# A change to a kernel

A Trainium2 kernel in raw Bass. Each change is traced through the code before it is run; then its result is given, and at the end why.

## The inputs

From the reference program:

~~~python
kernel_name = 'mk_macaron_d1_jaxref_r8_33ab12'
_drawn_inputs = setup_inputs
def setup_inputs(seed: int=0):
    np.random.seed(seed)
    _w = jnp.asarray
    def _L0_attn_setup():
        import jax, jax.numpy as jnp
        import numpy as np
        B, N, D = (4, 512, 128)
        EPS = 1e-05
        key = jax.random.key(seed)
        kx, kq, kk, kv, ka, kg, ko = jax.random.split(key, 7)
        s = D ** (-0.5)
        return {'x': jax.random.normal(kx, (B, N, D), dtype=jnp.float32), 'gamma': jnp.ones((D,), dtype=jnp.float32), 'wq': jax.random.normal(kq, (D, D), dtype=jnp.float32) * s, 'wk': jax.random.normal(kk, (D, D), dtype=jnp.float32) * s, 'wv': jax.random.normal(kv, (D, D), dtype=jnp.float32) * s, 'wa': jax.random.normal(ka, (D, 2 * D), dtype=jnp.float32) * s, 'wg': jax.random.normal(kg, (D, D), dtype=jnp.float32) * s, 'wo': jax.random.normal(ko, (D, D), dtype=jnp.float32) * s}
    _L0_attn_in = _L0_attn_setup()
    def _L0_ffn_setup():
        import jax, jax.numpy as jnp
        import numpy as np
        BLOCK = 16
        _GRID = jnp.array([0.0, 0.5, 1.0, 1.5, 2.0, 3.0, 4.0, 6.0], dtype=jnp.float32)
        _MID = jnp.array([0.25, 0.75, 1.25, 1.75, 2.5, 3.5, 5.0], dtype=jnp.float32)
        def fp4_quant_dequant(x):
            shape = x.shape
            xb = x.reshape(shape[:-1] + (shape[-1] // BLOCK, BLOCK))
            scale = jnp.max(jnp.abs(xb), axis=-1, keepdims=True) / 6.0
            scale = jnp.maximum(scale, jnp.float32(1e-12))
            xn = xb / scale
            idx = jnp.searchsorted(_MID, jnp.abs(xn))
            q = _GRID[idx] * jnp.sign(xn) * scale
            return q.reshape(shape)
        def fp4_linear(x, w):
            xq = fp4_quant_dequant(x)
            wq = fp4_quant_dequant(w)
            return jnp.einsum('bsk,nk->bsn', xq, wq)
        key = jax.random.key(seed)
        k1, k2, k3, k4 = jax.random.split(key, 4)
        H, I = (128, 352)
        x = jax.random.normal(k1, (4, 512, H), dtype=jnp.float32)
        w_gate = jax.random.normal(k2, (I, H), dtype=jnp.float32) * 0.02
        w_up = jax.random.normal(k3, (I, H), dtype=jnp.float32) * 0.02
        w_down = jax.random.normal(k4, (H, I), dtype=jnp.float32) * 0.02
        return {'x': x, 'w_gate': w_gate, 'w_up': w_up, 'w_down': w_down}
    _L0_ffn_in = _L0_ffn_setup()
    _d = {'L0_attn_x': _L0_attn_in['x'], 'L0_attn_gamma': _L0_attn_in['gamma'], 'L0_attn_wq': _L0_attn_in['wq'], 'L0_attn_wk': _L0_attn_in['wk'], 'L0_attn_wv': _L0_attn_in['wv'], 'L0_attn_wa': _L0_attn_in['wa'], 'L0_attn_wg': _L0_attn_in['wg'], 'L0_attn_wo': _L0_attn_in['wo'], 'L0_ffn_w_gate': _L0_ffn_in['w_gate'], 'L0_ffn_w_up': _L0_ffn_in['w_up'], 'L0_ffn_w_down': _L0_ffn_in['w_down']}
    _x0 = _d['L0_attn_x']
    _d['L0_attn_x'] = jax.random.normal(jax.random.fold_in(jax.random.key(seed), 1), (8, 256, 128), dtype=_x0.dtype)
    del _x0
    return _d
def setup_inputs(seed=0):
    import zlib
    import numpy as np
    out = dict(_drawn_inputs(seed))
    spreads = {'L0_attn_gamma': (1.0, 0.2)}
    factors = {'L0_ffn_w_gate': 4.936, 'L0_ffn_w_up': 4.626, 'L0_ffn_w_down': 4.722}
    for name, (base, spread) in spreads.items():
        noise = np.random.default_rng([zlib.crc32(name.encode()), seed]).standard_normal(out[name].shape)
        drawn = base * np.exp(spread * noise) if base else spread * noise
        out[name] = jnp.asarray(drawn.astype(out[name].dtype))
    for name, factor in factors.items():
        out[name] = (out[name] * factor).astype(out[name].dtype)
    return out
~~~

## The kernel

This version passes the check below. Parts that the changes do not touch are left out, as marked.

~~~python
from contextlib import ExitStack
import concourse.bass as bass
import numpy as np
from concourse import mybir
ALU = mybir.AluOpType
ACT = mybir.ActivationFunctionType
AX = mybir.AxisListType
F32 = mybir.dt.float32
BF16 = mybir.dt.bfloat16
P = 128
BANK = 512
BLOCK = 16
EPS = 1e-5
SIXTH = float(np.float32(1.0 / 6.0))
SCALE_MIN = 1e-12
TIE_DOWN = 1.0 + 2.0 ** -22
SQUARE_SCALE = float(2.0 ** 11 / np.sqrt(6.0))
MAGIC = float(2 ** 15 * round(4.0 / 3.0 * 2 ** 22 / 2 ** 15))
TO_INTEGER = float(1.5 * 2 ** 23)
TINY = 1e-18
def wait(eng, sem, value):
    if isinstance(value, int) and value <= 0:
        return
    eng.wait_ge(sem, value)
def macaron(nc, x, gamma, wq, wk, wv, wa, wg, wo, w_gate, w_up, w_down, out):
    B, N, D = x.shape
    I = w_gate.shape[0]
    assert D == P and N == 2 * P
    TILES = B * N // P
    PAIRS = TILES // 2
    XB = 2 * D // BLOCK
    HB = 2 * I // BLOCK
    PD = 2 * D
    PI = 2 * I
    CH = [(c, min(P, I - c)) for c in range(0, I, P)]
    NCH = len(CH)
    GU_COLS = 2 * NCH * D
    W_COLS = GU_COLS + I
    REST = CH[-1][1]
    LOADS = 4
    TL = TILES // LOADS
    CHUNK = BANK
    CHUNKS = B * N // CHUNK
    SEQS = CHUNK // N
    CHUNK_TILES = CHUNK // P
    x_v = x.rearrange("b (s p) d -> p (b s) d", p=P)
    out_v = out.rearrange("b (s p) d -> p (b s) d", p=P)
    with ExitStack() as ctx:
        def sb(name, shape, dt=F32):
            return ctx.enter_context(nc.sbuf_tensor(name, shape, dt))
        def sem(name):
            return ctx.enter_context(nc.semaphore(name))
        psum = ctx.enter_context(nc.psum_tensor("psum", [P, 8, BANK], F32))
        x_tok = sb("x_tok", [P, TILES, D])
        ident = sb("ident", [P, P])
        minus_half = sb("minus_half", [P, TILES])
        half_pi = sb("half_pi", [P, 1])
        warm = sb("warm", [P, 1])
        tiny = sb("tiny", [P, 1])
        zeros = sb("zeros", [P, CHUNK])
        w_raw = sb("w_raw", [P, W_COLS])
        w_amax = sb("w_amax", [P, W_COLS // BLOCK])
        w_nscale = sb("w_nscale", [P, W_COLS // BLOCK])
        w_inv = sb("w_inv", [P, W_COLS // BLOCK])
        w_sq = sb("w_sq", [P, W_COLS], BF16)
        w_round = sb("w_round", [P, W_COLS])
# ... lines 67 to 91 left out
        silu = sb("silu", [P, 2, 2, I])
        hid = sb("hid", [P, 2, PI])
        h_amax = sb("h_amax", [P, 2, HB])
        h_nscale = sb("h_nscale", [P, 2, HB])
        h_inv = sb("h_inv", [P, 2, HB])
        h_val = sb("h_val", [P, 2, PI])
        h_sq = sb("h_sq", [P, 2, PI], BF16)
        h_round = sb("h_round", [P, 2, PI])
        h_fp4 = sb("h_fp4", [P, 2, PI])
        h_T = sb("h_T", [P, 2, 2, NCH, P])
        L = B * N
# ... lines 103 to 121 left out
        GATE, UP, XT, HT, DOWN = 0, 2, 4, 5, 7
        A_RI, A_QK, A_VG = (0, 3), (1, 5), (2, 6)
        A_XT = 4
        A_OUT = (5, 6, 7, 5)
# ... lines 126 to 176 left out
        h_scaled = sem("h_scaled")
        h_inverse = sem("h_inverse")
        h_valued = sem("h_valued")
        h_squared = sem("h_squared")
        h_added = sem("h_added")
        h_rounded = sem("h_rounded")
        h_fp4ed = sem("h_fp4ed")
        h_turned = sem("h_turned")
        h_T_ready = sem("h_T_ready")
        down_ready = sem("down_ready")
# ... lines 187 to 225 left out
        attn_added = sem("attn_added")
        def wait_apart(eng, sem, value):
            eng.wait_ge(consts, 1)
            eng.wait_ge(sem, value)
        def there(k):
            return not isinstance(k, int) or 0 <= k < PAIRS
        def steps(eng, first, step):
            for k in range(2):
                step(first + k, k, k)
            with eng.Fori((first + 2) // 2, (first + PAIRS - 2) // 2) as j:
                for s in range(2):
                    step(2 * j + s, 2 * j + (s - first), s)
            for k in range(PAIRS - 2, PAIRS + 2):
                step(first + k, k, k % 2)
        def blocks(ap, n):
            return ap.rearrange("p (b k) -> p b k", k=BLOCK)
        def spread(ap, n):
            return ap.unsqueeze(2).to_broadcast([P, n, BLOCK])
        block = ctx.enter_context(nc.Block())
        @block.sync
        def _(sp):
            for n in range(LOADS):
                sp.dma_start(x_tok[:, n * TL:(n + 1) * TL, :], x_v[:, n * TL:(n + 1) * TL, :]).then_inc(x_in[n], 16)
                if n == 0:
                    sp.dma_start(w_raw[:, NCH * D:(2 * NCH - 1) * D].rearrange("p (c k) -> p c k", k=D),
                                 w_up[0:(NCH - 1) * P, :].rearrange("(c p) k -> p c k", p=P)).then_inc(w_in, 16)
                    sp.dma_start(w_raw[0:REST, (2 * NCH - 1) * D:2 * NCH * D], w_up[(NCH - 1) * P:I, :]).then_inc(w_in, 16)
            sp.dma_start(gamma_col[:, :], gamma.rearrange("(p o) -> p o", o=1)).then_inc(gamma_in, 16)
            for n, w in enumerate((wq, wk, wv, wg)):
                sp.dma_start(proj_raw[:, 2 + n, :], w).then_inc(proj_in, 16)
            sp.dma_start(proj_raw[:, 0:2, :], wa.rearrange("k (c n) -> k c n", c=2)).then_inc(proj_in, 16)
            sp.dma_start(wo_sb[:, :], wo).then_inc(proj_in, 16)
            with sp.Fori(0, PAIRS) as i:
                sp.wait_ge(ffn_added, PAIRS + 3 + i)
                sp.dma_start(out_v[:, bass.ds(2 * i, 2), :], x_tok[:, bass.ds(2 * i, 2), :]).then_inc(out_done, 16)
            sp.wait_ge(out_done, 16 * PAIRS)
        @block.tensor
        def _(pe):
            def turn_x(i, slot):
                pe.wait_ge(x_fp4ed, i + 1)
                wait(pe, x_T_ready, i)
                for t in range(2):
                    mm = nc.tensor.transpose(psum[:, XT, t * P:(t + 1) * P],
                                             x_fp4[:, slot, t * D:(t + 1) * D], ident[:, :])
                mm.then_inc(x_turned, 1)
            def gate_up_mm(i, slot, t):
                if t == 0:
                    pe.wait_ge(x_T_ready, i + 1)
                    wait(pe, hid_ready, i)
                nc.tensor.matmul(psum[:, GATE + t, 0:I], x_T[:, slot, t * P:(t + 1) * P], gate_T[:, :],
                                 start=True, stop=True)
                nc.tensor.matmul(psum[:, UP + t, 0:I], x_T[:, slot, t * P:(t + 1) * P], up_T[:, :],
                                 start=True, stop=True).then_inc(gate_up, 1)
            def turn_h(i, slot):
                pe.wait_ge(h_fp4ed, i + 1)
                pe.wait_ge(h_T_ready, i + 1)
                for t in range(2):
                    for c, (at, n) in enumerate(CH):
                        mm = nc.tensor.transpose(psum[0:n, HT + t, c * P:(c + 1) * P],
                                                 h_fp4[:, slot, t * I + at:t * I + at + n], ident[:, :])
                mm.then_inc(h_turned, 1)
            def down_mm(i, slot):
                pe.wait_ge(h_T_ready, i + 2)
                pe.wait_ge(ffn_added, i + 2)
                for t in range(2):
                    for c, (at, n) in enumerate(CH):
                        mm = nc.tensor.matmul(psum[:, DOWN, t * D:(t + 1) * D],
                                              h_T[0:n, slot, t, c, :], down_T[0:n, c, :],
                                              start=(c == 0), stop=(c == NCH - 1))
                mm.then_inc(down_ready, 1)
            def ffn(first):
                def step(i, k, slot):
                    if there(k + 1):
                        turn_x(i + 1, 1 - slot)
                    if there(k - 2):
                        turn_h(i - 2, slot)
                    if there(k + 1):
                        gate_up_mm(i + 1, 1 - slot, 0)
                    if there(k - 2):
                        down_mm(i - 2, slot)
                    if there(k + 1):
                        gate_up_mm(i + 1, 1 - slot, 1)
                    if first > 0 and isinstance(k, int) and k == 1:
                        pe.wait_ge(attn_added, CHUNKS)
                    if first == 0 and isinstance(k, int) and k == PAIRS - 2:
                        turn_a(0, 0)
                    if first == 0 and isinstance(k, int) and k == PAIRS - 1:
                        pe.wait_ge(proj_ready, 1)
                        project(0, 0)
                    if first == 0 and isinstance(k, int) and k == PAIRS:
                        turn_a(1, 1)
                turn_x(first, 0)
                if first == 0:
                    pe.wait_ge(w_ready, 2)
                else:
                    pe.wait_ge(kv_ready, PAIRS)
                    pe.wait_ge(q_gate_ready, PAIRS)
                for t in range(2):
                    gate_up_mm(first, 0, t)
                if first == 0:
                    turn_down_weights()
                    pe.wait_ge(w_ready, 4)
                    pe.wait_ge(ht_pad, 1)
                else:
                    project_out(CHUNKS - 1)
                steps(pe, first, step)
            def turn_down_weights():
                pe.wait_ge(w_fp4ed, 2)
                for c, (at, n) in enumerate(CH):
                    mm = nc.tensor.transpose(psum[0:n, DOWN, c * P:(c + 1) * P],
                                             w_raw[:, GU_COLS + at:GU_COLS + at + n], ident[:, :])
                mm.then_inc(w_turned, 1)
            def turn_a(i, slot):
                pe.wait_ge(a_normed, 2 * i + 2)
                wait(pe, a_T_ready, i)
                for t in range(2):
                    at = (2 * i + t) * D
                    mm = nc.tensor.transpose(psum[:, A_XT, t * P:(t + 1) * P], a_norm[:, at:at + D], ident[:, :])
                mm.then_inc(a_turned, 1)
            def project(i, slot):
                pe.wait_ge(a_T_ready, i + 1)
                if i == 0:
                    pe.wait_ge(hid_ready, PAIRS)
                wait(pe, a_squared, i - 1)
                wait(pe, y_half_ready, i - 1)
                wait(pe, gate_ready, i - 1)
                wait(pe, kv_ready, i - 1)
                for bank, half, w in ((A_RI, 0, 0), (A_RI, 1, 1), (A_QK, 0, 2), (A_QK, 1, 3), (A_VG, 0, 4), (A_VG, 1, 5)):
                    mm = nc.tensor.matmul(psum[:, bank[slot], half * N:(half + 1) * N], proj_w[:, w, :],
                                          a_T[:, slot, :], start=True, stop=True)
                mm.then_inc(projected, 1)
            def project_out(c):
                pe.wait_ge(y_ready, c + 1)
                wait(pe, attn_added, c - 2)
                for t in range(CHUNK_TILES):
                    at = c * CHUNK + t * P
                    mm = nc.tensor.matmul(psum[:, A_OUT[c], t * D:(t + 1) * D], y_out[:, at:at + P], wo_sb[:, :],
                                          start=True, stop=True)
                mm.then_inc(attn_out, 1)
            pe.wait_ge(ident_ready, 1)
            pe.wait_ge(w_fp4ed, 1)
            for m in range(2):
                for c, (at, n) in enumerate(CH):
                    mm = nc.tensor.transpose(psum[:, GATE + m, at:at + n],
                                             w_raw[0:n, (m * NCH + c) * D:(m * NCH + c + 1) * D], ident[0:n, 0:n])
                mm.then_inc(w_turned, 1)
            ffn(0)
            pe.wait_ge(h_T_ready, PAIRS + 1)
            for i in range(1, PAIRS):
                project(i, i % 2)
                if i == 1:
                    turn_a(2, 0)
                if i + 2 < PAIRS:
                    turn_a(i + 2, i % 2)
            pe.wait_ge(kv_ready, PAIRS)
            pe.wait_ge(gate_ready, PAIRS)
            for c in range(CHUNKS - 1):
                project_out(c)
            ffn(PAIRS)
        @block.scalar
        def _(act):
            def square_weights(n, a, b):
                act.wait_ge(w_valued, n)
                nc.scalar.activation(w_sq[:, a:b], w_raw[:, a:b], ACT.Square, scale=SQUARE_SCALE).then_inc(w_squared, 1)
            def turned_weights():
                act.wait_ge(w_turned, 1)
                nc.scalar.copy(gate_T[:, :], psum[:, GATE, 0:I]).then_inc(w_ready, 1)
                act.wait_ge(w_turned, 2)
                nc.scalar.copy(up_T[:, :], psum[:, GATE + 1, 0:I]).then_inc(w_ready, 1)
            def down_weights():
                act.wait_ge(w_turned, 3)
                nc.scalar.copy(down_T[:, 0:NCH - 1, :], psum[:, DOWN, 0:(NCH - 1) * P].rearrange("p (c n) -> p c n", n=D)
                               ).then_inc(w_ready, 1)
                nc.scalar.copy(down_T[0:REST, NCH - 1, :], psum[0:REST, DOWN, (NCH - 1) * P:NCH * P]).then_inc(w_ready, 1)
            def copy_a(i, slot):
                act.wait_ge(a_turned, i + 1)
                wait(act, projected, i - 1)
                nc.scalar.copy(a_T[:, slot, :], psum[:, A_XT, 0:PD]).then_inc(a_T_ready, 1)
            def take(i, slot):
                act.wait_ge(projected, i + 1)
                wait(act, kv_ready, i - 1)
                wait(act, q_gate_ready, i - 1)
                wait(act, radius2_ready, i - 1)
                nc.scalar.copy(qk[:, slot, :, :].rearrange("p h n -> p (h n)"), psum[:, A_QK[slot], :]).then_inc(qk_copied, 1)
                nc.scalar.activation(a_sq[:, slot, :, :].rearrange("p h n -> p (h n)"), psum[:, A_RI[slot], :],
                                     ACT.Square).then_inc(a_squared, 1)
                nc.scalar.activation(gate[:, slot, :], psum[:, A_VG[slot], N:2 * N], ACT.Silu).then_inc(gate_ready, 1)
            def norm_x(i, k, slot, first):
                if slot == 0:
                    wait_apart(act, norm_ready, k + 2 if first == 0 else k + 2 + 2 * (CHUNKS + PAIRS))
                for t in range(2):
                    at = bass.ds(2 * k + t, 1)
                    nc.scalar.activation(x_norm[:, slot, t * D:(t + 1) * D], x_tok[:, at, :].rearrange("p a b -> p (a b)"),
                                         ACT.Identity, scale=norm_scale[:, at], bias=norm_shift[:, at]
                                         ).then_inc(x_normed, 1)
            def square_x(i, slot):
                act.wait_ge(x_valued, i + 1)
                nc.scalar.activation(x_sq[:, slot, :], x_val[:, slot, :], ACT.Square,
                                     scale=SQUARE_SCALE).then_inc(x_squared, 1)
            def copy_x(i, slot):
                act.wait_ge(x_turned, i + 1)
                wait(act, gate_up, 2 * i - 2)
                nc.scalar.copy(x_T[:, slot, :], xT_ps).then_inc(x_T_ready, 1)
            def silu_gate(i, slot):
                act.wait_ge(gate_up, 2 * i + 2)
                nc.scalar.activation(silu[:, slot, :, :], gate_ps, ACT.Silu).then_inc(silu_ready, 1)
            def square_h(i, slot):
                act.wait_ge(h_valued, i + 1)
                nc.scalar.activation(h_sq[:, slot, :], h_val[:, slot, :], ACT.Square,
                                     scale=SQUARE_SCALE).then_inc(h_squared, 1)
            def copy_h(i, slot):
                act.wait_ge(h_turned, i + 3)
                act.wait_ge(down_ready, i + 1)
                nc.scalar.copy(h_T[:, slot, :, :, :].rearrange("p t c k -> p t (c k)"), hT_ps).then_inc(h_T_ready, 1)
            def ffn(first):
                def step(i, k, slot):
                    if there(k + 2):
                        norm_x(i + 2, k + 2, slot, first)
                    if there(k + 1):
                        copy_x(i + 1, 1 - slot)
                    if there(k - 1):
                        square_h(i - 1, 1 - slot)
                    if there(k - 2):
                        copy_h(i - 2, slot)
                    if there(k + 2):
                        square_x(i + 2, slot)
                    if there(k + 1):
                        silu_gate(i + 1, 1 - slot)
                    if first == 0 and isinstance(k, int) and k == PAIRS - 2:
                        copy_a(0, 0)
                    if first == 0 and isinstance(k, int) and k == PAIRS:
                        take(0, 0)
                        copy_a(1, 1)
                norm_x(first, 0, 0, first)
                norm_x(first + 1, 1, 1, first)
                if first == 0:
                    square_weights(1, 0, GU_COLS)
                square_x(first, 0)
                square_x(first + 1, 1)
                if first == 0:
                    turned_weights()
                copy_x(first, 0)
                if first == 0:
                    square_weights(2, GU_COLS, W_COLS)
                silu_gate(first, 0)
                if first == 0:
                    down_weights()
                steps(act, first, step)
# ... lines 474 to 488 left out
            for s in range(2):
                take(PAIRS - 2 + s, s)
            for c in range(CHUNKS):
                act.wait_ge(radius2_ready, 2 * c + 2)
                r = radius[:, bass.ds(c * CHUNK, CHUNK)]
                nc.scalar.activation(r, r, ACT.Sqrt).then_inc(radius_ready, 1)
            act.wait_ge(consts, 4)
            for c in range(CHUNKS):
                at = bass.ds(c * CHUNK, CHUNK)
                act.wait_ge(denom_ready, c + 1)
                nc.scalar.activation(recip[:, at], denom[:, at], ACT.Ln, bias=tiny[:, 0:1]).then_inc(log_ready, 1)
            for c in range(CHUNKS):
                at = bass.ds(c * CHUNK, CHUNK)
                act.wait_ge(log_ready, c + 1)
                nc.scalar.activation(recip[:, at], recip[:, at], ACT.Exp, scale=-1.0).then_inc(recip_ready, 1)
            for c in range(CHUNKS):
                at = bass.ds(c * CHUNK, CHUNK)
                act.wait_ge(tangent_ready, c + 1)
                nc.scalar.activation(turns[:, at], tangent[:, at], ACT.Arctan, scale=-2.0).then_inc(atan_ready, 1)
                act.wait_ge(denom_ready, c + 1)
                nc.scalar.activation(radius[:, at], radius[:, at], ACT.Tanh, scale=0.5).then_inc(tanh_ready, 1)
            nc.scalar.activation(warm[:, :], half_pi[:, :], ACT.Silu)
            for c in range(CHUNKS):
                at = bass.ds(c * CHUNK, CHUNK)
                act.wait_ge(frac_ready, c + 1)
                nc.scalar.activation(cosine[:, at], turns[:, at], ACT.Abs).then_inc(abs_ready, 1)
# ... lines 515 to 518 left out
            ffn(PAIRS)
        @block.gpsimd
        def _(pool):
            def layer_norm_scale(c, first):
                n = CHUNK_TILES
                at = slice(c * n, (c + 1) * n)
                count = c + 1 if first == 0 else CHUNKS + PAIRS + c + 1
                turned = c + 1 if first == 0 else CHUNKS + c + 1
                pool.wait_ge(varied, turned * n)
                nc.gpsimd.tensor_scalar(norm_sq[:, at], mean_var[:, at, 1], EPS, None, ALU.add).then_inc(norm_squared, 1)
                nc.gpsimd.tensor_scalar(norm_shift[:, at], mean_var[:, at, 0], -1.0, None, ALU.mult).then_inc(mean_turned, 1)
                pool.wait_ge(norm_squared, count)
                nc.gpsimd.tensor_tensor(norm_scale[:, at], norm_sq[:, at], minus_half[:, 0:n], ALU.pow).then_inc(norm_ready, 1)
                pool.wait_ge(mean_turned, turned)
                pool.wait_ge(norm_ready, 2 * count - 1)
                nc.gpsimd.tensor_tensor(norm_shift[:, at], norm_shift[:, at], norm_scale[:, at], ALU.mult
                                        ).then_inc(norm_ready, 1)
            def value_x(i, slot):
                pool.wait_ge(x_inverse, i + 1)
                nc.gpsimd.tensor_tensor(blocks(x_val[:, slot, :], XB), blocks(x_norm[:, slot, :], XB),
                                        spread(x_inv[:, slot, :], XB), ALU.mult).then_inc(x_valued, 1)
            def fp4_x(i, slot):
                pool.wait_ge(x_rounded, i + 1)
                wait(pool, x_turned, i - 1)
                nc.gpsimd.tensor_tensor(blocks(x_fp4[:, slot, :], XB), blocks(x_round[:, slot, :], XB),
                                        spread(x_nscale[:, slot, :], XB), ALU.mult).then_inc(x_fp4ed, 1)
            def value_h(i, slot):
                pool.wait_ge(h_inverse, i + 1)
                nc.gpsimd.tensor_tensor(blocks(h_val[:, slot, :], HB), blocks(hid[:, slot, :], HB),
                                        spread(h_inv[:, slot, :], HB), ALU.mult).then_inc(h_valued, 1)
            def fp4_h(i, slot):
                pool.wait_ge(h_rounded, i + 1)
                pool.wait_ge(h_turned, i + 1)
                nc.gpsimd.tensor_tensor(blocks(h_fp4[:, slot, :], HB), blocks(h_round[:, slot, :], HB),
                                        spread(h_nscale[:, slot, :], HB), ALU.mult).then_inc(h_fp4ed, 1)
            def attn_norm_scale(i, slot, varied):
                at = bass.ds(2 * i, 2)
                wait_apart(pool, pair_varied[0], varied)
                wait_apart(pool, pair_varied[1], varied)
                nc.gpsimd.tensor_scalar(pair_sq[:, slot, :], pair_mean_var[:, slot, :, 1], D + EPS, EPS * EPS,
                                        ALU.mult, ALU.add).then_inc(norm_squared, 1)
                nc.gpsimd.tensor_copy(mean[:, at], pair_mean_var[:, slot, :, 0]).then_inc(norm_ready, 1)
                pool.wait_ge(norm_squared, i + (CHUNKS + 1))
                nc.gpsimd.tensor_tensor(norm_scale[:, at], pair_sq[:, slot, :], minus_half[:, 0:2], ALU.pow
                                        ).then_inc(norm_ready, 1)
            def ffn(first):
                def step(i, k, slot):
                    if there(k + 2):
                        value_x(i + 2, slot)
                    if there(k):
                        value_h(i, slot)
                    if there(k + 2):
                        fp4_x(i + 2, slot)
                    if there(k - 1):
                        fp4_h(i - 1, 1 - slot)
                    if there(k - 2) and first == 0:
                        attn_norm_scale(i - 2, slot, i + 1)
                    if first > 0 and isinstance(k, int) and k == 0:
                        layer_norm_scale(CHUNKS - 1, PAIRS)
                for s in range(2):
                    value_x(first + s, s)
                for s in range(2):
                    fp4_x(first + s, s)
                if first > 0:
                    layer_norm_scale(CHUNKS - 2, PAIRS)
                else:
                    for c in range(1, CHUNKS):
                        layer_norm_scale(c, 0)
                    pool.wait_ge(gamma_in, 16)
                    nc.gpsimd.tensor_scalar(gamma_s[:, :], gamma_col[:, :], float(np.float32(np.sqrt(D))), None, ALU.mult
                                            ).then_inc(gamma_ready, 1)
                steps(pool, first, step)
            nc.gpsimd.memset(warm[:, :], 0.0).then_inc(warm_zero, 1)
            nc.gpsimd.memset(ident[:, :], 0.0).then_inc(ident_zero, 1)
            nc.gpsimd.memset(minus_half[:, :], -0.5).then_inc(consts, 1)
            nc.gpsimd.memset(half_pi[:, :], float(np.pi / 2)).then_inc(consts, 1)
            nc.gpsimd.memset(tiny[:, :], TINY).then_inc(consts, 1)
            nc.gpsimd.memset(zeros[:, :], 0.0).then_inc(consts, 1)
            pool.wait_ge(ident_zero, 1)
            nc.gpsimd.affine_select(out=ident[:, :], in_=ident[:, :], compare_op=ALU.not_equal, fill=1.0,
                                    base=0, pattern=[[-1, P]], channel_multiplier=1).then_inc(ident_ready, 1)
            pool.wait_ge(consts, 1)
            layer_norm_scale(0, 0)
            ffn(0)
            def attn_products(i, slot):
                at = bass.ds(i * N, N)
                pool.wait_ge(a_squared, i + 1)
                nc.gpsimd.tensor_tensor(radius[:, at], a_sq[:, slot, 0, :], a_sq[:, slot, 1, :], ALU.add
                                        ).then_inc(radius2_ready, 1)
                pool.wait_ge(qk_copied, i + 1)
                pool.wait_ge(gate_ready, i + 1)
                nc.gpsimd.tensor_tensor(q_gate[:, at], qk[:, slot, 0, :], gate[:, slot, :], ALU.mult
                                        ).then_inc(q_gate_ready, 1)
            with pool.Fori(0, PAIRS // 2) as j:
                i = 2 * j
                for s in range(2):
                    attn_products(i + s, s)
            for c in range(CHUNKS):
                at = bass.ds(c * CHUNK, CHUNK)
                pool.wait_ge(recip_ready, c + 1)
                pool.wait_ge(y_half_ready, 2 * c + 2)
                nc.gpsimd.tensor_tensor(y_half[:, at], y_half[:, at], recip[:, at], ALU.mult).then_inc(t0_ready, 1)
            for c in range(CHUNKS):
                at = bass.ds(c * CHUNK, CHUNK)
                pool.wait_ge(atan_ready, c + 1)
                nc.gpsimd.tensor_scalar(turns[:, at], turns[:, at], float(1.0 / np.pi), 0.0, ALU.mult, ALU.add
                                        ).then_inc(turn_ready, 1)
            def turn_kv(c):
                at = bass.ds(c * CHUNK, CHUNK)
                pool.wait_ge(sin_ready, c + 1)
                nc.gpsimd.tensor_tensor(y_half[:, at], kv[:, at], sine[:, at], ALU.mult).then_inc(kv_turned, 1)
                pool.wait_ge(cos_ready, c + 1)
                nc.gpsimd.tensor_tensor(denom[:, at], kv[:, at], cosine[:, at], ALU.mult).then_inc(kv_turned, 1)
            def sine_back(c):
                at = bass.ds(c * CHUNK, CHUNK)
                pool.wait_ge(scanned, 2 * c + 1)
                nc.gpsimd.tensor_tensor(y_half[:, at], sine[:, at], tangent[:, at], ALU.mult).then_inc(sin_back, 1)
            turn_kv(0)
            for c in range(CHUNKS):
                if c + 1 < CHUNKS:
                    turn_kv(c + 1)
                sine_back(c)
                if c > 1:
                    layer_norm_scale(c - 2, PAIRS)
            ffn(PAIRS)
        @block.vector
        def _(dve):
            dve.sem_inc(h_T_ready, 1)
            dve.sem_inc(pair_stated[0], 2)
            dve.sem_inc(pair_stated[1], 2)
            dve.sem_inc(pair_varied[0], 2)
            dve.sem_inc(pair_varied[1], 2)
            dve.sem_inc(ffn_added, 2)
            dve.sem_inc(down_ready, 2)
            dve.sem_inc(h_turned, 2)
            nc.vector.memset(psum[REST:P, HT:HT + 2, (NCH - 1) * P:NCH * P], 0.0).then_inc(ht_pad, 1)
            nc.vector.memset(w_raw[REST:P, (NCH - 1) * D:NCH * D], 0.0).then_inc(w_pad, 1)
            nc.vector.memset(w_raw[REST:P, (2 * NCH - 1) * D:2 * NCH * D], 0.0).then_inc(w_pad, 1)
            def chunk_stats(c, done):
                wait(dve, varied, (done - 1) * CHUNK_TILES)
                for t in range(CHUNK_TILES):
                    nc.vector.bn_stats(stats[:, t, :], x_tok[:, c * CHUNK_TILES + t, :]).then_inc(stated, 1)
                for t in range(CHUNK_TILES):
                    dve.wait_ge(stated, (done - 1) * CHUNK_TILES + t + 1)
                    nc.vector.bn_aggr(mean_var[:, c * CHUNK_TILES + t, :], stats[:, t, :]).then_inc(varied, 1)
            def normed(out, t):
                at = bass.ds(t, 1)
                return nc.vector.tensor_scalar(out, x_tok[:, at, :].rearrange("p a b -> p (a b)"),
                                               mean[:, at], norm_scale[:, at], ALU.subtract, ALU.mult)
            def block_amax(amax, src, n):
                return nc.vector.tensor_reduce(amax, blocks(src, n), AX.X, ALU.max, apply_absolute_value=True)
            def block_scale(amax, nscale, inv, scaled):
                nc.vector.tensor_scalar(nscale, amax, -SIXTH, -SCALE_MIN, ALU.mult, ALU.min).then_inc(scaled, 1)
                nc.vector.tensor_scalar(inv, amax, SIXTH * TIE_DOWN, SCALE_MIN * TIE_DOWN, ALU.mult, ALU.max
                                        ).then_inc(scaled, 1)
            def round_add(out, sq, val):
                return nc.vector.scalar_tensor_tensor(out=out, in0=sq, scalar=MAGIC, in1=val, op0=ALU.add, op1=ALU.add)
            def round_subtract(out, sq):
                return nc.vector.scalar_tensor_tensor(out=out, in0=sq, scalar=MAGIC, in1=out, op0=ALU.add, op1=ALU.subtract)
            def amax_x(i, slot):
                dve.wait_ge(x_normed, 2 * i + 2)
                block_amax(x_amax[:, slot, :], x_norm[:, slot, :], XB).then_inc(x_amaxed, 1)
            def scale_x(i, slot):
                dve.wait_ge(x_amaxed, i + 1)
                wait(dve, x_fp4ed, i - 1)
                block_scale(x_amax[:, slot, :], x_nscale[:, slot, :], x_inv[:, slot, :], x_scaled)
            def invert_x(i, slot):
                dve.wait_ge(x_scaled, 2 * i + 2)
                nc.vector.reciprocal(x_inv[:, slot, :], x_inv[:, slot, :]).then_inc(x_inverse, 1)
            def add_x(i, slot):
                dve.wait_ge(x_squared, i + 1)
                round_add(x_round[:, slot, :], x_sq[:, slot, :], x_val[:, slot, :]).then_inc(x_added, 1)
            def subtract_x(i, slot):
                dve.wait_ge(x_added, i + 1)
                round_subtract(x_round[:, slot, :], x_sq[:, slot, :]).then_inc(x_rounded, 1)
            def hidden(i, slot):
                dve.wait_ge(silu_ready, i + 1)
                nc.vector.tensor_tensor(hid[:, slot, :].rearrange("p (t n) -> p t n", t=2), silu[:, slot, :, :], up_ps,
                                        ALU.mult).then_inc(hid_ready, 1)
            def amax_h(i, slot):
                dve.wait_ge(hid_ready, i + 1)
                block_amax(h_amax[:, slot, :], hid[:, slot, :], HB).then_inc(h_amaxed, 1)
            def scale_h(i, slot):
                dve.wait_ge(h_amaxed, i + 1)
                wait(dve, h_fp4ed, i - 1)
                block_scale(h_amax[:, slot, :], h_nscale[:, slot, :], h_inv[:, slot, :], h_scaled)
            def invert_h(i, slot):
                dve.wait_ge(h_scaled, 2 * i + 2)
                nc.vector.reciprocal(h_inv[:, slot, :], h_inv[:, slot, :]).then_inc(h_inverse, 1)
            def add_h(i, slot):
                dve.wait_ge(h_squared, i + 1)
                round_add(h_round[:, slot, :], h_sq[:, slot, :], h_val[:, slot, :]).then_inc(h_added, 1)
            def subtract_h(i, slot):
                dve.wait_ge(h_added, i + 1)
                round_subtract(h_round[:, slot, :], h_sq[:, slot, :]).then_inc(h_rounded, 1)
            def ffn(first):
                def leave(i, k):
                    at = x_tok[:, bass.ds(2 * k, 2), :]
                    dve.wait_ge(down_ready, i + 3)
                    nc.vector.scalar_tensor_tensor(out=at, in0=down_ps.rearrange("p (t d) -> p t d", t=2),
                                                   scalar=0.5, in1=at, op0=ALU.mult, op1=ALU.add).then_inc(ffn_added, 1)
                def attn_stats(k, slot):
                    wait_apart(dve, ffn_added, k + 3)
                    for t in range(2):
                        nc.vector.bn_stats(stats[:, t, :], x_tok[:, bass.ds(2 * k + t, 1), :].rearrange("p a b -> p (a b)")
                                           ).then_inc(pair_stated[t], 1)
                    for t in range(2):
                        wait_apart(dve, pair_stated[t], k + 3)
                        nc.vector.bn_aggr(pair_mean_var[:, slot, t, :], stats[:, t, :]).then_inc(pair_varied[t], 1)
                def step(i, k, slot):
                    if there(k):
                        hidden(i, slot)
                    if there(k + 2):
                        amax_x(i + 2, slot)
                    if there(k):
                        amax_h(i, slot)
                    if there(k + 2):
                        scale_x(i + 2, slot)
                    if there(k):
                        scale_h(i, slot)
                    if there(k + 2):
                        invert_x(i + 2, slot)
                    if there(k):
                        invert_h(i, slot)
                    if there(k - 1):
                        add_h(i - 1, 1 - slot)
                    if there(k + 2):
                        add_x(i + 2, slot)
                        subtract_x(i + 2, slot)
                    if there(k - 1):
                        subtract_h(i - 1, 1 - slot)
                    if first == 0 and isinstance(k, int) and k == PAIRS:
                        for n in range(1, PAIRS - 2):
                            norm_a(n)
                    if there(k - 2):
                        leave(i - 2, k - 2)
                    if there(k - 2) and first == 0:
                        attn_stats(k - 2, slot)
                    if first > 0 and isinstance(k, int) and k == 0:
                        add_attn(CHUNKS - 1)
                    if first == 0 and isinstance(k, int) and k == PAIRS - 2:
                        norm_a(0)
                    if first == 0 and isinstance(k, int) and k == PAIRS:
                        from_psum(0, 0)
                steps(dve, first, step)
            def weights(n, a, b):
                ba, bb = a // BLOCK, b // BLOCK
                w, amax, nscale, inv = w_raw[:, a:b], w_amax[:, ba:bb], w_nscale[:, ba:bb], w_inv[:, ba:bb]
                def w_amax_scale():
                    block_amax(amax, w, bb - ba).then_inc(w_amaxed, 1)
                    dve.wait_ge(w_amaxed, n)
                    block_scale(amax, nscale, inv, w_scaled)
                    dve.wait_ge(w_scaled, 2 * n)
                    nc.vector.reciprocal(inv, inv).then_inc(w_inverse, 1)
                def w_value():
                    dve.wait_ge(w_inverse, n)
                    nc.vector.tensor_tensor(blocks(w, bb - ba), blocks(w, bb - ba), spread(inv, bb - ba), ALU.mult
                                            ).then_inc(w_valued, 1)
                def w_add():
                    dve.wait_ge(w_squared, n)
                    round_add(w_round[:, a:b], w_sq[:, a:b], w).then_inc(w_added, 1)
                def w_subtract():
                    dve.wait_ge(w_added, n)
                    round_subtract(w_round[:, a:b], w_sq[:, a:b]).then_inc(w_rounded, 1)
                def w_fp4():
                    dve.wait_ge(w_rounded, n)
                    nc.vector.tensor_tensor(blocks(w, bb - ba), blocks(w_round[:, a:b], bb - ba), spread(nscale, bb - ba),
                                            ALU.mult).then_inc(w_fp4ed, 1)
                return w_amax_scale, w_value, w_add, w_subtract, w_fp4
            def x_values(i):
                for stage in (amax_x, scale_x, invert_x):
                    for s in range(2):
                        stage(i + s, s)
            def x_rounding(i):
                for stage in (add_x, subtract_x):
                    for s in range(2):
                        stage(i + s, s)
            def norm_a(i):
                dve.wait_ge(norm_ready, 2 * (CHUNKS + i + 1))
                for t in range(2):
                    at = (2 * i + t) * D
                    normed(a_norm[:, at:at + D], 2 * i + t).then_inc(a_normed, 1)
# ... lines 801 to 819 left out
            w_value()
            x_values(0)
            w_add()
            w_subtract()
# ... lines 824 to 848 left out
            dve.wait_ge(real_ready, PAIRS)
            for c in range(CHUNKS):
                at = bass.ds(c * CHUNK, CHUNK)
                dve.wait_ge(radius_ready, c + 1)
                nc.vector.scalar_tensor_tensor(out=denom[:, at], in0=real_abs[:, at], scalar=2.0, in1=radius[:, at],
                                               op0=ALU.mult, op1=ALU.add).then_inc(denom_ready, 1)
            for c in range(CHUNKS):
                at = bass.ds(c * CHUNK, CHUNK)
                dve.wait_ge(recip_ready, c + 1)
                nc.vector.tensor_tensor(denom[:, at], denom[:, at], recip[:, at], ALU.mult).then_inc(product_ready, 1)
# ... lines 859 to 862 left out
            dve.wait_ge(consts, 4)
            for c in range(CHUNKS):
                at = bass.ds(c * CHUNK, CHUNK)
                dve.wait_ge(turn_ready, c + 1)
                nc.vector.tensor_tensor_scan(tangent[:, at], turns[:, at], zeros[:, :], 0.0, ALU.add, ALU.add
# ... lines 868 to 877 left out
                nc.vector.memset(coef[:, at].rearrange("p (b n) -> p b n", n=N)[:, :, 0:1], 0.0).then_inc(coef_cut, 1)
            def scans(c):
                at = bass.ds(c * CHUNK, CHUNK)
                dve.wait_ge(coef_cut, c + 1)
                dve.wait_ge(kv_turned, 2 * c + 1)
                nc.vector.tensor_tensor_scan(tangent[:, at], coef[:, at], y_half[:, at], 0.0, ALU.mult, ALU.add
                                             ).then_inc(scanned, 1)
                dve.wait_ge(kv_turned, 2 * c + 2)
                nc.vector.tensor_tensor_scan(recip[:, at], coef[:, at], denom[:, at], 0.0, ALU.mult, ALU.add
                                             ).then_inc(scanned, 1)
            def recombine(c):
                at = bass.ds(c * CHUNK, CHUNK)
                dve.wait_ge(scanned, 2 * c + 2)
                nc.vector.tensor_tensor(denom[:, at], cosine[:, at], recip[:, at], ALU.mult).then_inc(cos_back, 1)
                dve.wait_ge(cos_back, c + 1)
                dve.wait_ge(sin_back, c + 1)
                nc.vector.tensor_tensor(denom[:, at], denom[:, at], y_half[:, at], ALU.add).then_inc(y_sum, 1)
                dve.wait_ge(y_sum, c + 1)
                nc.vector.tensor_tensor(y_out[:, at], denom[:, at], q_gate[:, at], ALU.mult).then_inc(y_ready, 1)
            def add_attn(c):
                at = bass.ds(c * CHUNK_TILES, CHUNK_TILES)
                dve.wait_ge(attn_out, c + 1)
                nc.vector.tensor_tensor(x_tok[:, at, :].rearrange("p t d -> p (t d)"),
                                        psum[:, A_OUT[c], :],
                                        x_tok[:, at, :].rearrange("p t d -> p (t d)"), ALU.add).then_inc(attn_added, 1)
                dve.wait_ge(attn_added, c + 1)
                chunk_stats(c, CHUNKS + c + 1)
            dve.wait_ge(q_gate_ready, PAIRS)
            scans(0)
            scans(1)
            for c in range(CHUNKS):
                recombine(c)
                if c + 2 < CHUNKS:
                    scans(c + 2)
                if c < 2:
                    add_attn(c)
                if c == 1:
                    x_values(PAIRS)
                if c == 2:
                    x_rounding(PAIRS)
            add_attn(CHUNKS - 2)
            ffn(PAIRS)
_INS = ["L0_attn_x", "L0_attn_gamma", "L0_attn_wq", "L0_attn_wk", "L0_attn_wv", "L0_attn_wa", "L0_attn_wg", "L0_attn_wo",
        "L0_ffn_w_gate", "L0_ffn_w_up", "L0_ffn_w_down"]
_OUTS = [((8, 256, 128), "float32")]
def kernel(**inputs):
    import numpy as _np
    import concourse.bacc as _bacc
    from concourse import mybir as _mybir
    from concourse.bass_utils import run_bass_kernel_spmd as _run
    nc = _bacc.Bacc("TRN2", target_bir_lowering=False, num_devices=1)
    arrays, args = {}, []
    for name in _INS:
        a = _np.ascontiguousarray(inputs[name])
        arrays[f"in_{name}_dram"] = a
        args.append(nc.dram_tensor(f"in_{name}_dram", a.shape, _mybir.dt.from_np(a.dtype), kind="ExternalInput").ap())
    for i, (shape, dtype) in enumerate(_OUTS):
        dt = _mybir.dt.from_np(_np.dtype(dtype))
        args.append(nc.dram_tensor(f"out_{i}_dram", shape, dt, kind="ExternalOutput").ap())
    macaron(nc, *args)
    r = _run(nc, [arrays], core_ids=[0])
    return r.results[0]["out_0_dram"]
~~~

## The check

Each version is built for the chip and then run in the instruction-level simulator with its race detector on. The run must end, and the outputs must be finite and agree with the reference within bounds. A version can fail by a data race, a semaphore race, a deadlock, NaN or inf, wrong values, a read of memory that it has not written, or a refusal by the build. The simulator fills memory that was never written with NaN and refuses most reads of bytes that still belong to an earlier tile. The race detector takes semaphore waits and drains, with what follows from them, as order. Queue order serves between TensorE's matmuls and transposes, except in the row-tile case below; on another engine it does not order a compute instruction's write after an earlier compute instruction's read, whatever the distance. It also counts as data races, when nothing orders them, two engines on one PSUM bank and 32-partition quadrant, reads included; two matmuls from different row tiles of one tiling mode into one bank and quadrant; and two Pool instructions in which different Q7 cores both read or both write the same 16 partitions, the cores being counted from each operand's start partition. A wait on an engine's compute instruction covers its earlier compute instructions. Most reads of SBUF or PSUM bytes last written under another tensor's name are refused, padding included.

## Change 1, to the kernel above

~~~diff
--- before.py
+++ after.py
@@ -241,6 +241,17 @@
             return ap.rearrange("p (b k) -> p b k", k=BLOCK)
         def spread(ap, n):
             return ap.unsqueeze(2).to_broadcast([P, n, BLOCK])
+        def last(k):
+            return isinstance(k, int) and k == PAIRS - 1
+        def value_h(eng, tensor, i, slot):
+            eng.wait_ge(h_inverse, i + 1)
+            tensor.tensor_tensor(blocks(h_val[:, slot, :], HB), blocks(hid[:, slot, :], HB),
+                                 spread(h_inv[:, slot, :], HB), ALU.mult).then_inc(h_valued, 1)
+        def fp4_h(eng, tensor, i, slot):
+            eng.wait_ge(h_rounded, i + 1)
+            eng.wait_ge(h_turned, i + 1)
+            tensor.tensor_tensor(blocks(h_fp4[:, slot, :], HB), blocks(h_round[:, slot, :], HB),
+                                 spread(h_nscale[:, slot, :], HB), ALU.mult).then_inc(h_fp4ed, 1)
         block = ctx.enter_context(nc.Block())
         @block.sync
         def _(sp):
@@ -542,15 +553,6 @@
                 wait(pool, x_turned, i - 1)
                 nc.gpsimd.tensor_tensor(blocks(x_fp4[:, slot, :], XB), blocks(x_round[:, slot, :], XB),
                                         spread(x_nscale[:, slot, :], XB), ALU.mult).then_inc(x_fp4ed, 1)
-            def value_h(i, slot):
-                pool.wait_ge(h_inverse, i + 1)
-                nc.gpsimd.tensor_tensor(blocks(h_val[:, slot, :], HB), blocks(hid[:, slot, :], HB),
-                                        spread(h_inv[:, slot, :], HB), ALU.mult).then_inc(h_valued, 1)
-            def fp4_h(i, slot):
-                pool.wait_ge(h_rounded, i + 1)
-                pool.wait_ge(h_turned, i + 1)
-                nc.gpsimd.tensor_tensor(blocks(h_fp4[:, slot, :], HB), blocks(h_round[:, slot, :], HB),
-                                        spread(h_nscale[:, slot, :], HB), ALU.mult).then_inc(h_fp4ed, 1)
             def attn_norm_scale(i, slot, varied):
                 at = bass.ds(2 * i, 2)
                 wait_apart(pool, pair_varied[0], varied)
@@ -565,12 +567,12 @@
                 def step(i, k, slot):
                     if there(k + 2):
                         value_x(i + 2, slot)
-                    if there(k):
-                        value_h(i, slot)
+                    if there(k) and not last(k):
+                        value_h(pool, nc.gpsimd, i, slot)
                     if there(k + 2):
                         fp4_x(i + 2, slot)
-                    if there(k - 1):
-                        fp4_h(i - 1, 1 - slot)
+                    if there(k - 1) and not last(k - 1):
+                        fp4_h(pool, nc.gpsimd, i - 1, 1 - slot)
                     if there(k - 2) and first == 0:
                         attn_norm_scale(i - 2, slot, i + 1)
                     if first > 0 and isinstance(k, int) and k == 0:
@@ -740,6 +742,8 @@
                         invert_x(i + 2, slot)
                     if there(k):
                         invert_h(i, slot)
+                    if last(k):
+                        value_h(dve, nc.vector, i, slot)
                     if there(k - 1):
                         add_h(i - 1, 1 - slot)
                     if there(k + 2):
@@ -747,6 +751,8 @@
                         subtract_x(i + 2, slot)
                     if there(k - 1):
                         subtract_h(i - 1, 1 - slot)
+                    if last(k - 1):
+                        fp4_h(dve, nc.vector, i - 1, 1 - slot)
                     if first == 0 and isinstance(k, int) and k == PAIRS:
                         for n in range(1, PAIRS - 2):
                             norm_a(n)
~~~

### Trace

1. The hunks in order:
   - Helpers `last(k)`, `value_h(eng, tensor, ...)` and `fp4_h(eng, tensor, ...)` are added at the outer level. They touch `hid`, `h_inv`, `h_val`, `h_round`, `h_nscale`, `h_fp4` and the semaphores h_inverse, h_valued, h_rounded, h_turned, h_fp4ed.
   - The Pool-local versions of both helpers go.
   - The Pool step skips `value_h` at k == PAIRS-1 and `fp4_h` where k-1 == PAIRS-1.
   - The Vector step gains `value_h` at k == PAIRS-1, after `invert_h`.
   - The Vector step gains `fp4_h` at k == PAIRS, after `subtract_h`.

2. Shapes and trips. B=8, N=256 and P=128 give TILES=16, PAIRS=8, CHUNKS=4. `steps` issues k=0,1, then a loop over i = first+2..first+5, then k=6..9. In the loop k is `2 * j + (s - first)`, not an int, so `last` is False and `there` is True. `last(k)` is true only at the Python k=7, and `last(k - 1)` only at k=8. Each call passes the engine and the matching `nc` namespace. Per FFN, Pool does items 0..6 and Vector does item 7, so no item is lost or doubled.

3. Is the operation legal on Vector? `tensor_tensor` has fp32 SBUF operands, [P, 44, 16] with a broadcast of `h_inv` or `h_nscale`. `w_value` already uses this form with `spread(inv, ...)` on Vector. All operands start at partition 0, so the two-input quadrant hazard is absent. No space is added.

4. Vector `value_h(7)`, slot 1. It waits `h_inverse >= 8`, the reciprocal of `invert_h(7)`, which closes the read of `h_inv`. `hid` slot 1 was written by `hidden(7)`, and `amax_h(7)` waited `hid_ready >= 8`. `h_val` slot 1 was last read by `square_h(5)` and `add_h(5)`. `add_h(5)` waited h_squared 6, and `subtract_h(5)` waited h_added 6. Both reads are ordered before the new write.

5. h_valued now has two incrementing engines. Can Vector's increment for item 7 arrive before Pool's for item 6 and satisfy `act.wait_ge(h_valued, 7)` early? `add_h(6)`, which would imply it, stands after the new `value_h(7)` in Vector's step 7, so it gives no order. However `scale_h(7)` has `wait(dve, h_fp4ed, i - 1)`, value 6. The sixth increment is Pool's `fp4_h(5)`, issued in Pool step 6 after `value_h(6)`. A wait on an engine's compute instruction covers its earlier compute instructions, so `value_h(6)` has finished. The 7th increment is always Pool's and the 8th Vector's. In the second FFN, Pool's `value_h(8)` waits h_inverse 9, incremented by Vector after `value_h(7)`. h_valued is closed.

6. Vector `fp4_h(7)` data, slot 1. It reads `h_round` slot 1 under h_rounded 8, and `h_nscale` slot 1, written by `scale_h(7)` and covered by `h_scaled >= 16` in `invert_h(7)`. It overwrites `h_fp4` slot 1, last read by `turn_h(5)`. h_turned starts at 2 by `dve.sem_inc(h_turned, 2)`, so the wait for 8 means `turn_h(0..5)` are done. The data accesses close.

7. h_fp4ed now has two incrementing engines too. Pool's `fp4_h(6)` is meant to be the 7th increment and Vector's `fp4_h(7)` the 8th. TensorE runs `turn_h(6)` at k=8 with `pe.wait_ge(h_fp4ed, i + 1)`, value 7. Does anything before Vector's `fp4_h(7)` require Pool's `fp4_h(6)`?
   - `scale_h(7)` waits h_fp4ed 6, which reaches only `fp4_h(5)`.
   - h_turned 8 reaches `turn_h(5)`, which waits h_fp4ed 6. It does not reach item 6.
   - h_rounded 8 is Vector's own `subtract_h(7)`, which waits on its own h_added.
   - `add_h(7)` waits h_squared 8, from ScalarE's `square_h(7)`. That waits h_valued 8, now raised by Vector. ScalarE's earlier instructions include `copy_h(5)` (h_turned 8). `copy_h(6)` comes after `square_h(7)` in step 8.
   - `leave(5)` in Vector step 7 waits down_ready 8, that is `down_mm(5)`, which waits h_T_ready 7, that is `copy_h(5)`. Item 6 is absent.
   - `attn_stats(5)` waits ffn_added 8 and pair_stated, raised by Vector.
   - `norm_a(0)` in step 6 waits norm_ready 10, so `attn_norm_scale(0)`, which is far earlier.

8. The batch `norm_a(1..5)` in step 8 waits norm_ready up to 20, hence `attn_norm_scale(5)`. Pool issues that in step 7, after `fp4_h(6)`. This would give the order, but the batch is printed after the added `fp4_h(dve, nc.vector, i - 1, 1 - slot)`, so it cannot hold that instruction back. In the second FFN neither the batch nor `attn_norm_scale` exists.

9. Did the old code have this order? Both increments came from Pool, and the value-7 wait could be met only by `fp4_h(6)`. Also the old `value_h(7)` on Pool made h_valued 8 depend on Pool's progress through step 6. Moving it removed that link as well.

10. Does the missing edge reach a real consumer? Pool's `fp4_h(6)` waits h_rounded 7 from Vector step 7 and h_turned 7, then runs 704 elements per partition. Vector can meanwhile go through `leave(5)`, `attn_stats(5)`, `add_h(7)`, `subtract_h(7)` and `fp4_h(7)`. If Vector's increment arrives first, h_fp4ed goes 6 to 7, TensorE passes its wait and `turn_h(6)` reads `h_fp4` slot 0 while Pool may still be writing it. The intervening Vector work makes Pool likely to finish first in time, but that is no semaphore order. The wait for 7 can be met by either increment.

11. The second FFN repeats it: Pool `fp4_h(14)` against Vector `fp4_h(15)`, with TensorE waiting for 15. `scale_h(15)` waits only for 14. At the boundary, Pool's `fp4_h(8)` waits h_rounded 9 from Vector after `fp4_h(7)`, so that one is ordered.

12. The link lost in step 9 also served reuse of `pair_mean_var` slot 0: `attn_stats(6)` overwrites what `attn_norm_scale(4)` read. In Vector step 8, `norm_a(5)` waits norm_ready 20 before that, which covers Pool's `attn_norm_scale(4)`. It closes.

13. Deadlock: Pool `fp4_h(6)` needs `subtract_h(6)` and `turn_h(4)`. Vector `fp4_h(7)` needs `turn_h(5)`. TensorE `turn_h(7)` needs h_fp4ed 8. No cycle appears.

14. Weighing: values and NaN are unlikely on the usual timing, and space and legality are fine. The one fault is that h_fp4ed's 7th and 8th increments come from two unordered engines while TensorE waits for 7. It is present on every schedule as a missing order. The possible overlap on `h_fp4` slot 0 follows from the same fault and is secondary. The forecast is a semaphore race on h_fp4ed near the end of the first FFN.

Verdict before the run: it fails with a semaphore race (chance of passing: 9 in 100).

### Result

The version failed with a semaphore race.

~~~text
SemaphoreRace: DVE (I-1847) increments semaphore 157:h_fp4ed from 7 to 8 and is not ordered after PE (I-258)'s wait for it >= 7, which can be met by Pool (I-1257) (incremented it to 7) and also by this update: on hardware the wait may pass after either.
~~~

## Trying a fix

Step 7 names this fault: DVE I-1847 is `fp4_h(7)`, Pool I-1257 `fp4_h(6)`, PE I-258 the wait of `turn_h(6)` for `h_fp4ed` 7. Vector must wait for Pool's seventh increment, and the fifteenth in the second FFN; `h_valued` is already ordered by step 5.

~~~diff
--- before.py
+++ after.py
@@ -753,4 +753,5 @@
                         subtract_h(i - 1, 1 - slot)
                     if last(k - 1):
+                        dve.wait_ge(h_fp4ed, i - 1)
                         fp4_h(dve, nc.vector, i - 1, 1 - slot)
                     if first == 0 and isinstance(k, int) and k == PAIRS:
~~~

At k == PAIRS the item is i - 1, so the added wait asks for 7 in the first FFN and 15 in the second, both reachable only through Pool. Vector's increment then follows the counted ones. The new risk is deadlock, but Pool's `fp4_h(6)` needs only `subtract_h(6)` and `turn_h(4)`, both issued earlier. A second fault in left-out attention code remains possible but unlikely. Chance of passing: 90 in 100.

The patched version passed the check.

With the added wait the check finds no fault in either FFN; the patched version was not run on a chip. The patch cures the fault and gives up the overlap of Pool's preceding `fp4_h` with Vector's last one and with what Vector issues behind it. The wait need not be direct: waiting for `h_turned` 9, that is `turn_h(6)`, which itself waits for Pool's seventh increment, would also order it. "needs only" omits Pool's earlier `attn_norm_scale(4)`, whose inputs Vector also issued earlier.

## Why change 1 failed

The rule is the message's: an increment that a wait for at least a count did not count, and by which that wait can also be met, has to be ordered after that wait, or after the increments that it counted. Before the change Pool made every increment of `h_fp4ed`, so its own sequence kept them apart.

By the code, a chip could be harmed: with Vector first, TensorE may transpose `h_fp4` slot 0 while Pool has not finished item 6 (not run). Usual timing may hide it.

The trace in hindsight. Step 7 decided it, by listing what precedes Vector's `fp4_h(7)` and finding nothing later than Pool's item 5. Step 8 rightly placed the `norm_a` waits too late to help, and step 10 named the wait that either update can meet.

The first result names no `h_valued` pair, which agrees with step 5 but does not prove it; the patched version leaves `h_valued` as the change made it, and passes. The second-FFN case of step 11 is not named by the message. The code gives it the same gap, and the added wait covers it as well.

To carry over. When an item of a counted stage moves to another engine, check each wait for at least a count on the shared semaphore: every increment that it does not count, whichever engine makes it, is ordered after that wait or after the increments that it counts. An unchanged total is not enough. An order that a wait on the incrementing engine implies serves only if that wait stands before the instruction that increments.
